# A change to a kernel

A Trainium2 kernel in raw Bass. Each change is traced through the code before it is run; then its result is given, and at the end why.

## The inputs

From the reference program:

~~~python
kernel_name = 'mk_gnn_resnorm_d2_gnn_r8_30dd6c'
~~~

The reference program's inputs, by name, type and shape:

~~~text
x: float32 [6250, 128]
src: int32 [106250]
dst: int32 [106250]
edge_attr_3: float32 [106250, 3]
edge_type_4: int32 [106250]
edge_weight: float32 [106250]
L0_gnn_W_up0: float32 [32, 32]
L0_gnn_W_up1: float32 [32, 32]
L0_gnn_mlp_w0: float32 [8, 64]
L0_gnn_mlp_b0: float32 [64]
L0_gnn_mlp_w1: float32 [64, 64]
L0_gnn_mlp_b1: float32 [64]
L0_gnn_mlp_w2: float32 [64, 128]
L0_gnn_mlp_b2: float32 [128]
L0_gnn_W_out0: float32 [64, 32]
L0_gnn_W_out1: float32 [64, 32]
L1_gnn_W1: float32 [4, 256, 128]
L1_gnn_b1: float32 [4, 128]
L1_gnn_W2: float32 [4, 128, 128]
L1_gnn_b2: float32 [4, 128]
L1_gnn_attn_w: float32 [4, 256]
L1_gnn_attn_b: float32 [4]
L1_gnn_w_ih: float32 [384, 128]
L1_gnn_w_hh: float32 [384, 128]
L1_gnn_b_ih: float32 [384]
L1_gnn_b_hh: float32 [384]
L1_gnn_ln_gamma: float32 [128]
L1_gnn_ln_beta: float32 [128]
~~~

## The kernel

This version passes the check below. Parts that the changes do not touch are left out, as marked.

~~~python
import concourse.bass as bass
from concourse import mybir
from concourse.alu_op_type import AluOpType as ALU
from contextlib import ExitStack
P = 128
N = 6250
E = 106250
H = 128
MUL = 32
NB = 8
T = 4
WIN = 32
TPS = 8
PPS = TPS // 2
SLOTS = 4
LEAD = 2
LEAD_LONG = 6
STEPS = -(-E // (P * TPS))
# ... lines 19 to 21 left out
NP = NT * P
NACC = NP + 16
# ... lines 24 to 26 left out
PW = H + 1
# ... lines 28 to 33 left out
UN = 2 * P
UNITS = 23
# ... lines 36 to 40 left out
END = NT - UN * UNITS // P
LAG = 3
# ... lines 43 to 47 left out
ROWS = -(-(STEPS + 2) // 16) * 16
# ... lines 49 to 77 left out
def build(nc, a, out):
    top = ExitStack()
    with top:
        m = Mem(nc, top)
        k = dict(
            acc=m.sb("acc", [P, T * NACC]),
            ident=m.sb("ident", [P, P]),
# ... lines 85 to 91 left out
            part=m.sb("part", [P, 1]), minus_half=m.sb("minus_half", [P, 2]),
# ... lines 93 to 95 left out
        dram = dict(
# ... lines 97 to 101 left out
            x1=nc.dram_tensor("x1_d", [NP, H], f32).ap(),
# ... lines 103 to 106 left out
        later = update_weights(nc, m)
        with ExitStack() as until_edges1:
            later.update(between_weights(nc, Mem(nc, until_edges1)))
            with ExitStack() as layer0:
                w = layer0_weights(nc, Mem(nc, layer0))
                nodes = node_views(k, later)
                left0 = leftover0(nc, a, k, dram, w, nodes)
                mlp = first_mlp(Mem(nc, layer0))
# ... lines 115 to 122 stand in the diff
        w1=m.sb("w1", [P, P]), b1=m.sb("b1", [P, 1]),
        w2=m.sb("w2", [P, 2 * P]),
        b2=m.sb("b2", [3, 4 * P], bf16), ones=m.sb("ones", [3, P], bf16),
# ... lines 126 to 137 left out
def layer0_silu(e, w, mlp, layer, value):
    mm, ok = (mlp["h1_mm"], mlp["h1_ok"]) if layer == 1 else (mlp["h2_mm"], mlp["h2_ok"])
    e.wait_ge(mm, value)
    e.activation(mlp[f"h{layer}"][:], mlp["ps_h"][:], ACT.Silu, bias=w[f"b{layer - 1}"][:]).then_inc(ok, 1)
# ... lines 142 to 152 left out
def update_weights(nc, m):
    return dict(
        w2=m.sb("w2_1", [P, T, H]), b2=m.sb("b2_1", [P, H]), w_ih=m.sb("w_ih", [P, 3 * H]),
        w_hh=m.sb("w_hh", [P, 3 * H]), b_ih=m.sb("b_ih", [P, 3]), b_hh=m.sb("b_hh", [P, 3]),
        gamma=m.sb("gamma", [P, H]), beta=m.sb("beta", [P, H]), w_q=m.sb("w_q", [P, T, PW]),
    )
def node_views(k, later):
    at = 2 * NACC0
    v = {}
    for name, n in (("sums", 2 * UN), ("x_in", UN), ("x1", UN), ("x1_t", UN), ("p_buf", 2 * T * PW), ("w_out", 2 * H), ("bias", T * PW // 2),
                    ("x_in_e", END * P), ("x1_e", END * P), ("x1_te", END * P), ("p_buf_e", END * T * PW)):
        v[name] = k["acc"][:, at:at + n]
        at = at + n
# ... lines 166 to 179 left out
def load_later(e, a, w, v, sem):
    pairs = []
    for c in range(3):
        rows = slice(MUL * c, MUL * (c + 1))
        pairs += [(w["out_a"][rows, :], a["W_out1"][MUL:2 * MUL, :]), (w["out_b"][rows, :], a["W_out1"][0:MUL, :])]
    pairs += [(w["out_a"][3 * MUL:P, :], a["W_out0"][0:MUL, :]), (w["out_b"][3 * MUL:P, :], a["W_out0"][MUL:2 * MUL, :])]
    for part, tab in enumerate((w["w_p"], w["w_q"])):
        rows = slice(H * part, H * (part + 1))
# ... lines 188 to 204 left out
def prepare(nc, a, k, dram, w, mlp):
    with ExitStack() as ctx:
        m = Mem(nc, ctx)
        acc = k["acc"]
        cols = SPC * HALF
        at = 2 * NACC0
# ... lines 211 to 224 left out
        rows, row = ROWS, TPS * P
# ... lines 226 to 237 left out
        XT, BANKS, OWN_TABS = GRP * P, 3, 5
        x_t = [w["gx"][:, u].rearrange("p t f -> p (t f)")[:, 0:XT] for u in range(SLOTS)]
# ... lines 240 to 255 left out
        len_ok, exp_ok, norm_ok, root_ok, hits_ok, count_ok, idx_ok = (m.sem(n) for n in (
# ... lines 257 to 260 left out
        def load_rows_t(e, g):
            e.dma_start(x_t[g], a["x_t"][:, g * XT:(g + 1) * XT]).then_inc(ld_x[g], 16)
        with nc.Block(no_gpsimd_drain=True) as block:
# ... lines 264 to 305 left out
            def _(e):
                def node_rows(g):
                    e.wait_ge(mm_ok, g + 1)
                    e.activation(tab[g], ps_m[:, g % 2, 0:GRP, :], ACT.Copy, scale=float(MUL) ** -0.5)\
                        .then_inc(tab_ok, 1)
# ... lines 311 to 408 left out
                own.did(e.tensor_scalar(full_r[:], k["part"][:], float(CH * P), float(CH * P - WIN), ALU.mult, ALU.add))
# ... lines 410 to 417 left out
                    own.then(e.tensor_scalar(b2_of[:, r:r + 1], k["part"][0:3, :], float(r), None, ALU.is_equal))
# ... lines 419 to 470 left out
                def node_rows(g):
                    e.wait_ge(ld_x[g], 16)
                    if g >= 2:
                        e.wait_ge(tab_ok, g - 1)
                    for t in range(GRP):
                        last = e.matmul(ps_m[:, g % 2, t, :], x_t[g][:, t * P:(t + 1) * P], w_up[:],
                                        start=True, stop=True)
                    last.then_inc(mm_ok, 1)
# ... lines 479 to 543 left out
    for bank in range(2):
        e.matmul(ps_w[:, 4 * bank:4 * bank + 4, :], w["ones"][:], w["b2"][:], start=True, stop=False)
    for t in range(PPS):
        last = e.matmul(ps_w[:, 2 * t:2 * t + 2, :], h2[:, t * P:(t + 1) * P], w["w2"][:], start=False,
                        stop=t % 2 == 1)
# ... lines 549 to 579 left out
def edges0(nc, a, k, dram, w, later, v, mlp, left):
    with ExitStack() as ctx:
# ... lines 582 to 586 left out
        stats, mv, rstd = m.sb("stats0", [P, END, 6]), m.sb("mv0", [P, END, 2]), m.sb("rstd0", [P, END])
# ... lines 588 to 593 left out
        used, half_ok, plain_ok, ws_ok, y_ok, own, sum_mm, acc_own = (
            m.sem(n) for n in ("used", "half_ok", "plain_ok", "ws_ok", "y_ok", "own0", "sum_mm", "acc_own"))
        later_ld, iota_ok, w_ok, w_own, sums_ok = (m.sem(n) for n in ("later_ld", "iota_ok", "w_ok", "w_own0",
                                                                                "sums_ok0"))
        o_mm, x_ld, x_used, own_x, var_ok, root_ok, x1_ok, t_mm, t_ok, p_mm, p_even, p_odd = (
            m.sem(n + "_0") for n in ("o_mm", "x_ld", "x_used", "own_x", "var_ok", "root_ok", "x1_ok",
                                      "t_mm", "t_ok", "p_mm", "p_even", "p_odd"))
# ... lines 601 to 606 left out
        acc = k["acc"][:, 0:2 * NACC0].rearrange("p (b n) -> p b n", b=2)
# ... lines 608 to 614 left out
        with nc.Block(no_gpsimd_drain=True) as block:
# ... lines 616 to 733 left out
                def root(value, tiles):
                    e.wait_ge(var_ok, value)
                    e.activation(rstd[:, tiles], rstd[:, tiles], ACT.Sqrt).then_inc(root_ok, 1)
# ... lines 737 to 918 left out
            def _(e):
# ... lines 920 to 929 left out
                def residual(x1, out, x_in, x_value, done, tiles):
                    e.wait_ge(o_mm, done + 2)
                    e.wait_ge(*x_value)
                    e.scalar_tensor_tensor(x1, out, 1.0 / ((2 * MUL) ** 0.5 * 16.0), x_in, ALU.mult, ALU.add)\
                        .then_inc(x_used, 1)
                    e.wait_ge(x_used, done + 2)
                    for t in range(tiles.start, tiles.stop):
                        last = e.bn_stats(stats[:, t, :], x1[:, t - tiles.start, :])
                    last.then_inc(own_x, 1)
                    e.wait_ge(own_x, done * OWN_X + 1)
                    e.sem_inc(gate_x, 1)
                    for t in range(tiles.start, tiles.stop):
                        last = e.bn_aggr(mv[:, t, :], stats[:, t, :])
                    last.then_inc(own_x, 1)
                    e.wait_ge(own_x, done * OWN_X + 2)
                    e.tensor_scalar(rstd[:, tiles], mv[:, tiles, 1], LN_EPS, None, ALU.add).then_inc(var_ok, 1)
                def normalise(x1, done, tiles):
                    e.wait_ge(root_ok, done + 1)
                    e.reciprocal(rstd[:, tiles], rstd[:, tiles]).then_inc(own_x, 1)
                    e.wait_ge(own_x, done * OWN_X + 3)
                    norm_apply(e, x1, x1, mv, rstd, tiles).then_inc(x1_ok, 1)
# ... lines 951 to 959 left out
                def weights():
# ... lines 961 to 965 left out
                    for c in range(3):
                        rows, cols = slice(MUL * c, MUL * (c + 1)), slice(MUL + c, MUL + c + 3 * (MUL - 1) + 1, 3)
                        e.tensor_copy(w_out[rows, 0, cols], later["out_a"][rows, :])
                        e.tensor_copy(w_out[rows, 1, cols], later["out_b"][rows, :])
                    rows = slice(3 * MUL, P)
# ... lines 971 to 975 left out
                        own_w.then(e.tensor_scalar(row_of[:, r:r + 1], k["part"][0:3, :], float(r), None, ALU.is_equal))
# ... lines 977 to 984 left out
                def last_part(part):
                    j, h, u, tiles = STEPS - 1, 1, SLOTS - 1, parts[part]
                    wt, x, mine = tiles_of(ps_w[:, h])[:, tiles], tiles_of(gx[:, u])[:, tiles], Part(msgs[h], tiles)
                    return (wt, x[:, :, 0, :], x[:, :, 1:4, :],
                            w["y"][:, j * TPS + tiles.start:j * TPS + tiles.stop, :], mine)
                def last_first(part):
                    wt, s, vec, y, mine = last_part(part)
# ... lines 992 to 995 left out
                    mine.vy_product(e, vec, y).then_inc(own, 1)
                    e.wait_ge(w_mm, STEPS)
                    mine.ws_product(e, wt, s).then_inc(ws_ok, 1)
                    mine.w0_product(e, wt, s)
                    mine.w2_product(e, wt, vec).then_inc(half_ok, 1)
                def last_second(part):
                    wt, s, vec, y, mine = last_part(part)
                    e.wait_ge(ws_ok, STEPS + part)
                    mine.all_components(e, y)
                    for c in (1, 2):
                        e.wait_ge(own, (STEPS - 1 + part) * 3 + c)
                        mine.dot_sum(e, c).then_inc(own, 1)
                    e.wait_ge(own, (STEPS - 1 + part) * 3 + 3)
                    mine.w3_product(e, wt).then_inc(plain_ok, 1)
                def messages(i, u, first=False, unit=False, before=False, whole=False):
                    j, h = i * SLOTS + u, u % 2
                    wt, x, mine = tiles_of(ps_w[:, h]), tiles_of(gx[:, u]), msgs[h]
                    s, vec, y = x[:, :, 0, :], x[:, :, 1:4, :], w["y"][:, bass.ds(j * TPS, TPS), :]
                    e.wait_ge(landed[u], i * (16 * TPS) + 16 * TPS)
                    mine.vy_product(e, vec, y).then_inc(own, 1)
                    e.wait_ge(w_mm, j + 1)
                    mine.ws_product(e, wt, s).then_inc(ws_ok, 1)
                    mine.w0_product(e, wt, s)
                    mine.w2_product(e, wt, vec).then_inc(half_ok, 1)
# ... lines 1020 to 1023 left out
                    mine.dot_sum(e, 1).then_inc(own, 1)
# ... lines 1025 to 1029 left out
                    mine.dot_sum(e, 2).then_inc(own, 1)
                    e.wait_ge(own, j * 3 + 3)
                    mine.w3_product(e, wt).then_inc(plain_ok, 1)
# ... lines 1033 to 1047 left out
                e.memset(k["acc"][:, KEY_AT:KEY_AT + TPS * P // 2], 0.0).then_inc(acc_own, 1)
# ... lines 1049 to 1074 left out
                flag = left.flag(e, "vector")
                for t in range(END):
                    e.wait_ge(p_mm, 4 * UNITS + 2 * t + 1)
                    e.tensor_copy(v["p_buf_e"][:, t, 0:HW], ends[2 * t][:, 0:HW]).then_inc(p_even, 1)
                left.run(e, "vector", flag)
class Turns:
# ... lines 1081 to 1084 left out
    def emit(self, e, name, plan, done=0, index=()):
        for x in plan:
            if isinstance(x[0], int):
# ... lines 1088 to 1091 left out
                done = done + count * size
            else:
                who, work = x
                if who == name:
                    e.wait_ge(self.turn, done + 1)
                    e.sem_inc(self.gate, 1)
                    work(e, index).then_inc(self.turn, 1)
                done = done + 1
class Left:
    def __init__(self, k, m, layer, plan):
        self.k, self.layer, self.turns = k, layer, Turns(m.sem("turn"), m.sem("turn_gate"))
        self.plan = [(who, lambda e, _: e.nop()) for who in ("gpsimd", "scalar", "tensor", "vector")] + plan
    def flag(self, e, name):
        flag = e.alloc_register(f"left{self.layer}_{name}")
        e.load([flag], self.k["n_left"][0:1, self.layer:self.layer + 1])
        return flag
    def run(self, e, name, flag):
        with e.If_ne(flag, 0):
            if name == "sync":
# ... lines 1111 to 1126 stand in the diff
    return e.nop()
def gather_all(e, idx, table, buf, sem):
    for t in range(TPS):
        e.indirect_dma_start(out=buf[:, t, :], out_offset=None, in_=table,
                             in_offset=bass.IndirectOffsetOnAxis(ap=idx[:, t:t + 1], axis=0)).then_inc(sem, 16)
def leftover0(nc, a, k, dram, w, v):
    with ExitStack() as ctx:
# ... lines 1134 to 1141 left out
        stats, mv, rstd = (m.sb(n + "_l", [P, c]) for n, c in (("stats", 6), ("mv", 2), ("rstd", 1)))
# ... lines 1143 to 1146 left out
        acc = k["acc"][:, 0:2 * NACC0].rearrange("p (b n) -> p b n", b=2)
# ... lines 1148 to 1176 left out
        def add(e, index):
            at = acc[:, :, bass.ds(index[1] * P, P)]
# ... lines 1179 to 1190 left out
        def root(e, index):
            e.preload_act_table(ACT.Sqrt)
            return e.activation(rstd[:], rstd[:], ACT.Sqrt)
# ... lines 1194 to 1199 left out
        def store(e, index):
            nodes = bass.ds(index[0] * P, P)
            e.dma_start(dram["x1"][nodes, :], x_row[:]).then_inc(out_l, 16)
            e.dma_start(dram["x1_t"][:, nodes], x1_t[:]).then_inc(out_l, 16)
# ... lines 1204 to 1236 left out
def leftover1(nc, a, k, dram, w, out):
    with ExitStack() as ctx:
# ... lines 1239 to 1248 left out
        acc = k["acc"][:].rearrange("p (t n) -> p t n", t=T)
        x_t, agg, gate_r, gate_z, cand, diff, x_row, row = (m.sb(n + "_r", [P, P]) for n in (
            "x_t", "agg", "gate_r", "gate_z", "cand", "diff", "x_row", "row"))
        b_rz, stats, mv, rstd = (m.sb(n + "_r", [P, c]) for n, c in (("b_rz", 2), ("stats", 6), ("mv", 2), ("rstd", 1)))
# ... lines 1253 to 1286 left out
        def add(e, index):
            at = acc[:, :, bass.ds(index[1] * P, P)]
# ... lines 1289 to 1292 left out
        def load_nodes(e, index):
            nodes = bass.ds(index[0] * P, P)
            e.dma_start(x_t[:], dram["x1_t"][:, nodes]).then_inc(in_r, 16)
            e.dma_start(x_row[:], dram["x1"][nodes, :]).then_inc(in_r, 16)
            return arrived(e, in_r, index[0] * 32 + (STEPS * 48 + 32), nop)
        def node_sums(e, index):
            nodes = bass.ds(index[0] * P, P)
# ... lines 1300 to 1315 left out
        def root(e, index):
            e.preload_act_table(ACT.Sqrt)
            return e.activation(rstd[:], rstd[:], ACT.Sqrt)
# ... lines 1319 to 1331 left out
        every_node = [
# ... lines 1333 to 1336 left out
            ("vector", lambda e, _: e.scalar_tensor_tensor(cand[:], ps_g[:, 2 * P:3 * P], w["b_hh"][:, 2:3], gate_r[:],
                                                           ALU.add, ALU.mult)),
            product(cand, cand, ps_g[:, 3 * P:4 * P], ALU.add),
            ("scalar", lambda e, _: e.activation(cand[:], cand[:], ACT.Tanh, bias=w["b_ih"][:, 2:3])),
            ("vector", differ), product(diff, diff, gate_z, ALU.mult), product(diff, diff, cand, ALU.add),
            ("tensor", lambda e, _: e.transpose(ps_g[:, 0:P], diff[:], k["ident"][:])),
            ("vector", lambda e, _: e.tensor_copy(row[:], ps_g[:, 0:P])),
            *norm,
            product(row, row, w["gamma"], ALU.mult), product(row, row, x_row, ALU.add),
            product(row, row, w["beta"], ALU.add),
# ... lines 1347 to 1353 stand in the diff
            ("vector", lambda e, _: e.tensor_tensor(sc_t[:], sc_t[:], spread(score[:], 2, T), ALU.mult)),
            ("scalar", hidden),
            (NT, [("vector", match), ("vector", match_type), ("tensor", sums), ("vector", add)]),
        ]), (NT, every_node)])
def norm_apply(e, x, out, mv, rstd, tiles):
    for t in range(tiles.start, tiles.stop):
# ... lines 1360 to 1366 stand in the diff
        NQ = len(groups)
        idx, idx_in = k["idx1"], k["idx_in1"]
# ... lines 1369 to 1377 left out
        ps_e = m.ps("ps_e", [P, NQ, 512])
# ... lines 1379 to 1381 left out
        iota, part = ps_row[:, 2 * PPS * WIN:2 * PPS * WIN + P], ps_row[:, 3 * P:3 * P + 1]
# ... lines 1383 to 1385 left out
        (used, hot_ok, hx_ok, e_mm, pre_ok, score_ok, hid_ok, sc_ok, sum_mm, acc_own, score_own, zero_ok) = (
            m.sem(n + "_1") for n in ("used", "hot_ok", "hx_ok", "e_mm", "pre_ok", "score_ok", "hid_ok",
                                      "sc_ok", "sum_mm", "acc_own", "score_own", "zero_ok"))
        w2, b2, w_ih, w_hh, b_ih, b_hh, gamma, beta = (later[n] for n in (
# ... lines 1390 to 1407 left out
        stats, mv, rstd = m.sb("stats_v", [P, 6, 6]), m.sb("mv_v", [P, 6, 2]), m.sb("rstd_v", [P, 6])
        ps_u = m.ps("ps_v", [P, 2, 512])
        (b_ok, a_mm, a_ok, rz_mm, rz_ok, hi_mm, cand_ok, tanh_ok, new_ok, n_mm, mid_ok, xt_ld, xt_used, xr_ld, xr_used,
         y_ok, y_st, own_f, own_n, var_ok, root_ok, rec_ok, res_ok, end_f, end_n, end_var, end_root) = (
            m.sem(n + "_v") for n in ("b_ok", "a_mm", "a_ok", "rz_mm", "rz_ok", "hi_mm", "cand_ok", "tanh_ok", "new_ok",
# ... lines 1413 to 1415 left out
        acc = k["acc"][:].rearrange("p (t n) -> p t n", t=T)
        x1_g = dram["x1"].rearrange("(t p) f -> p t f", p=P)
        out_g = out.rearrange("(t p) f -> p t f", p=P)
        REST = ((UNITS, UN), (UNITS + 1, NP - (UNITS + 1) * UN))
        OWN_F, OWN_N = 3, 6
        usual = dict(places(unit_area, UN), sums=ps_u[:, 0], gates=ps_u[:, 1], rows=ps_u[:, 1], at=0, own_f=own_f, own_n=own_n,
                     var_ok=var_ok, root_ok=root_ok)
        spare = [gp[:, u].rearrange("p t f -> p (t f)") for u in range(2)]
        before_rest = dict(usual, rows=ps_e[:, 2])
        first_rest = dict(usual, at=2, **{name: spare[1][:, c * UN:(c + 1) * UN] for c, name in enumerate(("x_t",))},
                          **{name: spare[1][:, c * UN:(c + 1) * UN].rearrange("p (b f) -> p b f", f=H)
                             for c, name in ((1, "x_row"), (2, "mid"))})
        last_rest = dict(places(spare[0], P), sums=ps_e[:, 0], gates=ps_e[:, 1], rows=ps_e[:, 1], at=4, own_f=end_f, own_n=end_n,
                         var_ok=end_var, root_ok=end_root)
        iota_ok = m.sem("iota_ok1")
# ... lines 1431 to 1436 stand in the diff
                    e.dma_start(win[:, h, p, :], dram["q_tab"][bass.ds(start * T, P), :]).then_inc(win_in[h], 16)
            def load_row(e, j, h):
# ... lines 1439 to 1442 left out
            @block.sync
            def _(e):
# ... lines 1445 to 1494 left out
                def load_x_t(g, n, z):
                    e.dma_start(z["x_t"][:, 0:n], dram["x1_t"][:, bass.ds(g * UN, n)]).then_inc(xt_ld, 16)
                def load_x_row(g, n, z):
                    e.dma_start(z["x_row"][:, 0:n // P, :], x1_g[:, bass.ds(g * (UN // P), n // P), :]).then_inc(xr_ld, 16)
                def store(g, n, z):
                    e.wait_ge(y_ok, g + 1)
                    e.dma_start(out_g[:, bass.ds(g * (UN // P), n // P), :], z["mid"][:, 0:n // P, :]).then_inc(y_st, 16)
                for s in (xt_used, xr_used):
                    e.sem_inc(s, 1)
                e.sem_inc(y_st, 16)
                e.wait_ge(xt_used, 1)
                load_x_t(0, UN, usual)
                e.wait_ge(xr_used, 1)
                load_x_row(0, UN, usual)
                with e.Fori(1, UNITS) as g:
                    e.wait_ge(xt_used, g + 1)
                    load_x_t(g, UN, usual)
                    store(g - 1, UN, usual)
                    e.wait_ge(xr_used, g + 1)
                    load_x_row(g, UN, usual)
                for (g, n), z, u in zip(REST, (first_rest, last_rest), (1, 0)):
# ... lines 1516 to 1532 stand in the diff
                    e.wait_ge(idx_in[u], 16)
                    e.sem_inc(gate, 1)
                    gather_step(e, idx, dram["p_tab"], gp, landed, u)
                gather_loop(e, idx, idx_in, dram["p_tab"], gp, landed, used, gate, landed[SLOTS - 1])
                def root(g, n, c, z):
# ... lines 1538 to 1549 stand in the diff
                def rows(j, h):
                    for q, mine in enumerate(groups):
                        e.wait_ge(pre_ok, j * NQ + (q + 1))
                        e.activation(score[:, h, mine], hid[:, h, mine, H], ACT.Sigmoid).then_inc(score_ok, 1)
                        e.wait_ge(score_ok, j * NQ + (q + 1))
                        for t in range(mine.start, mine.stop):
# ... lines 1556 to 1558 left out
                def copy_sums(g, n, z=usual):
                    e.wait_ge(a_mm, g + 1)
                    e.activation(z["agg"][:, 0:n], z["sums"][:, 0:n], ACT.Copy).then_inc(a_ok, 1)
                def gates(g, n, z=usual):
                    e.wait_ge(rz_mm, g + 1)
                    for c, to in enumerate((z["gate_r"], z["gate_z"])):
                        e.activation(to[:, 0:n], z["gates"][:, c * UN:c * UN + n], ACT.Sigmoid, bias=b_rz[:, c:c + 1])\
                            .then_inc(rz_ok, 1)
# ... lines 1567 to 1572 stand in the diff
                    e.activation(rstd[:, 0:2], rstd[:, 0:2], ACT.Sqrt).then_inc(root_ok, 1)
                    e.preload_act_table(ACT.Sigmoid)
                def table_out(c, s):
# ... lines 1576 to 1588 left out
                def steps(i, unit, before, first=False, last=False, table=False):
                    for u in range(SLOTS):
# ... lines 1591 to 1600 left out
                        if not last or u < SLOTS - 2:
                            e.wait_ge(e_mm, i * (NQ * SLOTS) + (NQ * u + NQ))
# ... lines 1603 to 1637 left out
                (g, n), (g2, n2) = REST
                copy_sums(g, n, first_rest)
                gates(g, n, first_rest)
                copy_sums(g2, n2, last_rest)
# ... lines 1642 to 1647 stand in the diff
                    mine = groups[q]
                    for t in range(mine.start, mine.stop):
                        at = (t - mine.start) * PW
                        last = e.matmul(ps_e[:, q, at:at + PW], hot_x[:, h, t, :], win[:, h, t // 2, :],
                                        start=True, stop=True)
                    last.then_inc(e_mm, 1)
                def node_sums(g, n, steps_done, z=usual):
                    nodes = bass.ds(g * UN, n)
                    e.wait_ge(acc_own, steps_done * PPS + 1)
                    e.wait_ge(score_own, steps_done * PPS + 1)
                    if z is not last_rest:
                        e.wait_ge(cand_ok, g + 1)
                    for t in range(T):
                        e.matmul(z["sums"][:, 0:n], w2[:, t, :], acc[:, t, nodes], start=t == 0, stop=False)
                    e.matmul(z["sums"][:, 0:n], b2[:], k["acc_s"][:, nodes], start=False, stop=True).then_inc(a_mm, 1)
                def node_gates(g, n, z=usual):
                    e.wait_ge(a_ok, g + 1)
                    e.wait_ge(xt_ld, g * 16 + 16)
                    if z is usual:
                        e.wait_ge(mid_ok, g + 1)
                    for c in range(2):
                        to = z["gates"][:, c * UN:c * UN + n]
                        e.matmul(to, w_ih[:, c * H:(c + 1) * H], z["agg"][:, 0:n], start=True, stop=False)
                        last = e.matmul(to, w_hh[:, c * H:(c + 1) * H], z["x_t"][:, 0:n], start=False, stop=True)
                    last.then_inc(rz_mm, 1)
                def node_candidates(g, n, z=usual):
# ... lines 1674 to 1679 stand in the diff
                        last = e.transpose(z["rows"][:, b * P:(b + 1) * P], z["diff"][:, b * P:(b + 1) * P], k["ident"][:])
                    last.then_inc(n_mm, 1)
# ... lines 1682 to 1688 left out
                def steps(i, unit, before, table=False, final=False):
                    for u in range(SLOTS):
                        h, j = u % 2, i * SLOTS + u
                        if not final or u < SLOTS - 1:
                            e.wait_ge(hx_ok, j + 2)
                            e.wait_ge(win_in[1 - h], i * (16 * PPS * SLOTS // 2) + 16 * PPS * (u // 2 + 1 + h))
                            for q in range(NQ):
                                e.wait_ge(pre_ok, i * (NQ * SLOTS) + (NQ * u + q + 1))
                                receivers(1 - h, q)
                        else:
                            node_sums(*REST[0], STEPS - 1, first_rest)
                        if table:
                            q_table(i, u + AHEAD, 0)
                        if before and u == 0:
                            node_rows(i - (LAG + 1), UN)
# ... lines 1704 to 1706 left out
                            node_gates(i - LAG, UN)
                        if unit and u == 2:
# ... lines 1709 to 1714 stand in the diff
                                         start=t % 2 == 0, stop=t % 2 == 1)
                        if table:
# ... lines 1717 to 1733 left out
                for q in range(NQ):
# ... lines 1735 to 1741 left out
                steps(LAG, True, False)
                with e.Fori(LAG + 1, LOOPS - 1) as i:
# ... lines 1744 to 1757 stand in the diff
                    e.wait_ge(row_in[h], value)
                    e.tensor_tensor(hot_x[:, h].rearrange("p t n -> p (t n)"), key_row[:, h, :],
# ... lines 1760 to 1768 left out
                def adds(j, h):
                    starts = run_starts(e, k, j, regs)
                    e.wait_ge(sum_mm, j + 1)
                    for p in range(PPS):
                        at = acc[:, :, bass.ds(starts[p], WIN)]
                        mine = slice(WIN * p, WIN * p + T)
# ... lines 1775 to 1779 left out
                        e.tensor_tensor(at_s, at_s, ps_s[mine, h, p, :], ALU.add).then_inc(score_own, 1)
# ... lines 1781 to 1785 left out
                def edge_rows(i, u, before, clear=False, final=False):
# ... lines 1787 to 1792 left out
                    for q, mine in enumerate(groups):
                        n = mine.stop - mine.start
                        e.wait_ge(e_mm, j * NQ + (q + 1))
                        e.tensor_tensor(hid[:, h, mine, :], ps_e[:, q, 0:n * PW].rearrange("p (t n) -> p t n", t=n),
                                        gp[:, u, mine, :], ALU.add).then_inc(pre_ok, 1)
                    if not final or u < SLOTS - 2:
# ... lines 1799 to 1801 left out
                    e.wait_ge(pre_ok, j * NQ + NQ)
                    e.sem_inc(used, 1)
                    if clear:
# ... lines 1805 to 1811 stand in the diff
                        one_hot(bass.ds(j * TPS + TPS, TPS), 1 - h)
                    e.wait_ge(score_ok, j * NQ + NQ)
                    e.wait_ge(hot_ok, j + 1)
                    for n in range(2):
# ... lines 1816 to 1825 stand in the diff
                    for b in range(n // P):
                        last = e.bn_aggr(mv[:, c + b, :], stats[:, c + b, :])
                    last.then_inc(z["own_n"], 1)
# ... lines 1829 to 1840 stand in the diff
                    return last
                def candidate(g, n, z=usual):
                    own, cand, sums = z["own_f"], z["cand"], z["sums"]
                    e.wait_ge(rz_ok, g * 2 + 2)
# ... lines 1845 to 1851 stand in the diff
                    e.wait_ge(tanh_ok, g + 1)
                    e.wait_ge(xt_ld, g * 16 + 16)
                    e.tensor_tensor(diff[:, 0:n], x_t[:, 0:n], cand[:, 0:n], ALU.subtract).then_inc(own, 1)
                    e.tensor_tensor(cand[:, 0:n], cand[:, 0:n], x_t[:, 0:n], ALU.add).then_inc(xt_used, 1)
                    e.wait_ge(own, done + 2)
                    e.tensor_tensor(diff[:, 0:n], diff[:, 0:n], z["gate_z"][:, 0:n], ALU.mult).then_inc(own, 1)
                    e.wait_ge(own, done + 3)
                    e.wait_ge(xt_used, g + 2)
# ... lines 1860 to 1874 stand in the diff
                    e.wait_ge(own, done + 4)
                    e.tensor_tensor(rows, rows, z["x_row"][:, 0:n // P, :], ALU.add).then_inc(xr_used, 1)
# ... lines 1877 to 1885 stand in the diff
                            adds(STEPS - 2, 0)
                        edge_rows(i, u, not first or u > 0, first and u == 1, last)
                        if first and u == 0:
                            clear_first(0, CH)
                        if before and u == 0:
                            new_rows(i - (LAG + 1), UN)
                        if before and u == 1:
                            residual(i - (LAG + 1), UN)
# ... lines 1894 to 1901 left out
                e.tensor_copy(part, k["part"][:]).then_inc(iota_ok, 1)
# ... lines 1903 to 1909 left out
                sums0 = k["acc"][:, 0:2 * NACC0].rearrange("p (b n) -> p b n", b=2)
# ... lines 1911 to 1916 left out
                    steps(i, False, False, False)
                steps(LAG, False, True, False)
# ... lines 1919 to 1941 stand in the diff
    from concourse.bass_utils import run_bass_kernel_spmd
    arrays = lay_out(np, inputs)
# ... lines 1944 to 1989 left out
~~~

## The check

Each version is built for the chip and then run in the instruction-level simulator with its race detector on. The run must end, and the outputs must be finite and agree with the reference within bounds. A version can fail by a data race, a semaphore race, a deadlock, NaN or inf, wrong values, a read of memory that it has not written, or a refusal by the build. The simulator fills memory that was never written with NaN and refuses most reads of bytes that still belong to an earlier tile. The race detector takes semaphore waits and drains, with what follows from them, as order. Queue order serves between TensorE's matmuls and transposes, except in the row-tile case below; on another engine it does not order a compute instruction's write after an earlier compute instruction's read, whatever the distance. It also counts as data races, when nothing orders them, two engines on one PSUM bank and 32-partition quadrant, reads included; two matmuls from different row tiles of one tiling mode into one bank and quadrant; and two Pool instructions in which different Q7 cores both read or both write the same 16 partitions, the cores being counted from each operand's start partition. A wait on an engine's compute instruction covers its earlier compute instructions. Most reads of SBUF or PSUM bytes last written under another tensor's name are refused, padding included.

## Change 1, to the kernel above

~~~diff
--- before.py
+++ after.py
@@ -115,8 +115,8 @@
                 prepare(nc, a, k, dram, dict(w, b2_1=later["b2"]), mlp)
                 edges0(nc, a, k, dram, w, later, nodes, mlp, left0)
         k["acc_s"] = m.sb("acc_s", [P, NACC])
-        edges1(nc, k, dram, later, nodes, out)
-        leftover1(nc, a, k, dram, later, out)
+        left1 = leftover1(nc, a, k, dram, later, out)
+        edges1(nc, k, dram, later, nodes, out, left1)
 def layer0_weights(nc, m):
     return dict(
         w0=m.sb("w0", [2 * NB, P]), b0=m.sb("b0", [P, 1]),
@@ -1111,16 +1111,6 @@
                 e.wait_ge(self.k["last_st"], 32)
                 e.sem_inc(self.turns.turn, 1)
             self.turns.emit(e, name, self.plan)
-def run_if_left(nc, k, m, layer, plan):
-    left = Left(k, m, layer, plan)
-    with nc.Block(no_gpsimd_drain=True) as block:
-        def part(name):
-            def run(e):
-                left.run(e, name, left.flag(e, name))
-            return run
-        for name, where in (("sync", block.sync), ("gpsimd", block.gpsimd), ("scalar", block.scalar),
-                            ("tensor", block.tensor), ("vector", block.vector)):
-            where(part(name))
 def arrived(e, sem, value, turn_nop):
     e.wait_ge(sem, value)
     e.sem_inc(turn_nop, 1)
@@ -1347,7 +1337,7 @@
             *norm,
             ("sync", store),
         ]
-        run_if_left(nc, k, m, 1, [("gpsimd", lambda e, _: e.memset(k["acc"][:], 0.0)),
+        return Left(k, m, 1, [("gpsimd", lambda e, _: e.memset(k["acc"][:], 0.0)),
                                   ("vector", lambda e, _: e.memset(k["acc_s"][:], 0.0)), (STEPS, [
             ("sync", load), ("gpsimd", gather), ("vector", add_rows),
             ("scalar", lambda e, _: e.activation(score[:], gp[:, :, H], ACT.Sigmoid)),
@@ -1360,7 +1350,7 @@
         last = e.tensor_scalar(out[:, t, :], x[:, t, :], mv[:, t, 0:1], rstd[:, t:t + 1],
                                ALU.subtract, ALU.mult)
     return last
-def edges1(nc, k, dram, later, nodes, out):
+def edges1(nc, k, dram, later, nodes, out, left):
     with ExitStack() as ctx:
         m = Mem(nc, ctx)
         groups = (slice(0, 3), slice(3, 6), slice(6, TPS))
@@ -1431,6 +1421,8 @@
         minus_half = k["minus_half"]
         def own_count(g, z):
             return 0 if z is last_rest else g
+        def own_f_count(g, z):
+            return own_count(g, z) * OWN_F - (1 if z is first_rest else 0)
         with nc.Block(no_gpsimd_drain=True) as block:
             def load_windows(e, regs, j, h):
                 for p, start in enumerate(run_starts(e, k, j, regs)):
@@ -1516,17 +1508,17 @@
                     e.wait_ge(used, SLOTS + STEPS - SLOTS + u + 1)
                     e.wait_ge(xt_ld, 16 * g)
                     load_x_t(g, n, z)
-                    e.wait_ge(xr_ld, 16 * g)
-                    load_x_row(g, n, z)
+                flag = left.flag(e, "sync")
                 store(UNITS - 1, UN, usual)
                 for (g, n), z in zip(REST, (first_rest, last_rest)):
                     store(g, n, z)
                 e.wait_ge(xt_ld, 16 * (UNITS + 2))
-                e.wait_ge(xr_ld, 16 * (UNITS + 2))
-                e.wait_ge(y_st, 16 * (UNITS + 3))
+                e.wait_ge(xr_ld, 16 * UNITS)
                 for h in range(2):
                     e.wait_ge(win_in[h], 16 * PPS * (STEPS // 2))
                     e.wait_ge(row_in[h], 16 * (STEPS // 2))
+                e.wait_ge(y_st, 16 * (UNITS + 3))
+                left.run(e, "sync", flag)
             @block.gpsimd
             def _(e):
                 for u in range(SLOTS):
@@ -1538,12 +1530,9 @@
                     mine = rstd[:, z["at"]:z["at"] + n // P]
                     e.wait_ge(z["var_ok"], own_count(g, z) * 2 + (c + 1))
                     e.tensor_tensor(mine, mine, minus_half[:, 0:n // P], ALU.pow).then_inc(z["root_ok"], 1)
-                (g, n), (g2, n2) = REST
                 for c in range(2):
-                    root(g - 1, UN, c, before_rest)
-                for c in range(2):
-                    root(g, n, c, first_rest)
-                    root(g2, n2, c, last_rest)
+                    root(UNITS - 1, UN, c, before_rest)
+                left.run(e, "gpsimd", left.flag(e, "gpsimd"))
             @block.scalar
             def _(e):
                 regs = start_registers(e, "window_a")
@@ -1567,6 +1556,10 @@
                 def candidate(g, n, z=usual):
                     e.wait_ge(cand_ok, g + 2)
                     e.activation(z["cand"][:, 0:n], z["cand"][:, 0:n], ACT.Tanh, bias=b_ih[:, 2:3]).then_inc(tanh_ok, 1)
+                def end_root(g, n, c, z):
+                    mine = rstd[:, z["at"]:z["at"] + n // P]
+                    e.wait_ge(z["var_ok"], own_count(g, z) * 2 + (c + 1))
+                    e.activation(mine, mine, ACT.Sqrt).then_inc(z["root_ok"], 1)
                 def root(g, c):
                     e.preload_act_table(ACT.Sqrt)
                     e.wait_ge(var_ok, g * 2 + (c + 1))
@@ -1642,6 +1635,12 @@
                 candidate(g, n, first_rest)
                 gates(g2, n2, last_rest)
                 candidate(g2, n2, last_rest)
+                e.preload_act_table(ACT.Sqrt)
+                flag = left.flag(e, "scalar")
+                for c in range(2):
+                    end_root(g, n, c, first_rest)
+                    end_root(g2, n2, c, last_rest)
+                left.run(e, "scalar", flag)
             @block.tensor
             def _(e):
                 def receivers(h, q):
@@ -1674,6 +1673,24 @@
                     e.matmul(z["sums"][:, 0:n], w_hh[:, 2 * H:3 * H], z["x_t"][:, 0:n], start=True, stop=True)
                     e.matmul(z["sums"][:, UN:UN + n], w_ih[:, 2 * H:3 * H], z["agg"][:, 0:n], start=True, stop=True)\
                         .then_inc(hi_mm, 1)
+                def rest_rows(g, n, z):
+                    e.wait_ge(tanh_ok, g + 1)
+                    e.wait_ge(xt_ld, g * 16 + 16)
+                    if z is before_rest:
+                        e.wait_ge(pre_ok, STEPS * NQ)
+                    for b in range(n // P):
+                        mine = slice(b * P, (b + 1) * P)
+                        e.matmul(z["rows"][:, UN + b * P:UN + (b + 1) * P], z["x_t"][:, mine], k["ident"][:],
+                                 start=True, stop=False)
+                        e.matmul(z["rows"][:, UN + b * P:UN + (b + 1) * P], k["ident"][:], beta[:],
+                                 start=False, stop=True)
+                    for b in range(n // P):
+                        mine = slice(b * P, (b + 1) * P)
+                        for c, part in enumerate(("x_t", "cand", "diff")):
+                            if b == 0 and c == 2:
+                                e.wait_ge(new_ok, g + 1)
+                            last = e.matmul(z["rows"][:, mine], z[part][:, mine], k["ident"][:], start=c == 0, stop=c == 2)
+                    last.then_inc(n_mm, 1)
                 def node_rows(g, n, z=usual):
                     e.wait_ge(new_ok, g + 1)
                     for b in range(n // P):
@@ -1709,6 +1726,8 @@
                             node_candidates(i - LAG, UN)
                         e.wait_ge(hot_ok, j + 1)
                         for q, mine in enumerate(groups):
+                            if final and u == SLOTS - 1 and q == NQ - 1:
+                                rest_rows(UNITS - 1, UN, before_rest)
                             e.wait_ge(hid_ok, i * (NQ * SLOTS) + (NQ * u + q + 1))
                             for t in range(mine.start, mine.stop):
                                 e.matmul(ps_g[:, h, t // 2, :], hid[:, h, t, 0:H], hot[:, h, t, :],
@@ -1744,14 +1763,15 @@
                     steps(i, True, True)
                 steps(LOOPS - 1, True, True, final=True)
                 (g, n), (g2, n2) = REST
-                node_rows(g - 1, UN, before_rest)
                 node_gates(g, n, first_rest)
                 node_candidates(g, n, first_rest)
                 node_sums(g2, n2, STEPS, last_rest)
                 node_gates(g2, n2, last_rest)
                 node_candidates(g2, n2, last_rest)
-                node_rows(g, n, first_rest)
-                node_rows(g2, n2, last_rest)
+                flag = left.flag(e, "tensor")
+                rest_rows(g, n, first_rest)
+                rest_rows(g2, n2, last_rest)
+                left.run(e, "tensor", flag)
             @block.vector
             def _(e):
                 def rows_hot(h, value):
@@ -1805,7 +1825,7 @@
                         clear_first(CH, AHEAD)
                         e.wait_ge(zero_ok, 5)
                     if final and u == SLOTS - 1:
-                        blend(i - LAG, UN)
+                        rest_blend(i - LAG, UN, before_rest)
                     elif before:
                         adds(j - 1, 1 - h)
                     if not final or u < SLOTS - 1:
@@ -1816,10 +1836,51 @@
                         last = e.tensor_tensor(sc[:, n, :, 0:T], hot_t[:, h, n::2, :],
                                                spread(score[:, h, n::2], 2, T), ALU.mult)
                     last.then_inc(sc_ok, 1)
-                def moments(g, n, at, z):
+                def rest_blend(g, n, z):
+                    own, done, cand, diff, x_t = z["own_f"], own_f_count(g, z), z["cand"], z["diff"], z["x_t"]
+                    e.wait_ge(tanh_ok, g + 1)
+                    e.wait_ge(xt_ld, g * 16 + 16)
+                    e.tensor_tensor(diff[:, 0:n], x_t[:, 0:n], cand[:, 0:n], ALU.subtract).then_inc(own, 1)
+                    e.wait_ge(own, done + 2)
+                    e.tensor_tensor(diff[:, 0:n], diff[:, 0:n], z["gate_z"][:, 0:n], ALU.mult).then_inc(new_ok, 1)
+                def rest_moments(g, n, z):
+                    e.wait_ge(n_mm, g + 1)
+                    moments(g, n, 0, z, z["rows"][:, 0:n].rearrange("p (b f) -> p b f", f=H))
+                def scaled(g, n, z):
+                    c, rows = z["at"], z["rows"][:, 0:n].rearrange("p (b f) -> p b f", f=H)
+                    for b in range(n // P):
+                        last = e.scalar_tensor_tensor(z["mid"][:, b, :], rows[:, b, :], mv[:, c + b, 0:1], gamma[:],
+                                                      ALU.subtract, ALU.mult)
+                    last.then_inc(z["own_n"], 1)
+                def rest_residual(g, n, by_pool, z):
+                    c, done = z["at"], own_count(g, z) * OWN_N
+                    x_rows = z["rows"][:, UN:UN + n].rearrange("p (b f) -> p b f", f=H)
+                    inverse_root(g, 0, by_pool, z)
+                    e.wait_ge(z["own_n"], done + 3)
+                    for b in range(n // P):
+                        last = e.scalar_tensor_tensor(z["mid"][:, b, :], z["mid"][:, b, :], rstd[:, c + b:c + b + 1],
+                                                      x_rows[:, b, :], ALU.mult, ALU.add)
+                    last.then_inc(z["own_n"], 1)
+                    e.wait_ge(z["own_n"], done + 4)
+                    moments(g, n, 4, z, z["mid"])
+                def inverse_root(g, at, by_pool, z):
+                    e.wait_ge(z["root_ok"], own_count(g, z) * 2 + (at + 1))
+                    if not by_pool:
+                        c, n = z["at"], 1 if z is last_rest else 2
+                        e.reciprocal(rstd[:, c:c + n], rstd[:, c:c + n]).then_inc(rec_ok, 1)
+                        rest_rec = 2 * UNITS - 2 + 2 * at + (2 if z is last_rest else 1)
+                        e.wait_ge(rec_ok, rest_rec)
+                def rest_result(g, n, by_pool, z):
+                    c = z["at"]
+                    inverse_root(g, 1, by_pool, z)
+                    for b in range(n // P):
+                        last = e.tensor_scalar(z["mid"][:, b, :], z["mid"][:, b, :], mv[:, c + b, 0:1],
+                                               rstd[:, c + b:c + b + 1], ALU.subtract, ALU.mult)
+                    last.then_inc(y_ok, 1)
+                def moments(g, n, at, z, rows):
                     done, c = own_count(g, z) * OWN_N + at, z["at"]
                     for b in range(n // P):
-                        last = e.bn_stats(stats[:, c + b, :], z["mid"][:, b, :])
+                        last = e.bn_stats(stats[:, c + b, :], rows[:, b, :])
                     last.then_inc(z["own_n"], 1)
                     e.wait_ge(z["own_n"], done + 1)
                     e.sem_inc(gate_v, 1)
@@ -1829,12 +1890,11 @@
                     e.wait_ge(z["own_n"], done + 2)
                     e.tensor_scalar(rstd[:, c:c + n // P], mv[:, c:c + n // P, 1], LN_EPS, None, ALU.add)\
                         .then_inc(z["var_ok"], 1)
-                def normalise(g, n, at, by_pool, z):
+                def normalise(g, n, at, z):
                     c = z["at"]
                     e.wait_ge(z["root_ok"], own_count(g, z) * 2 + (at + 1))
-                    if not by_pool:
-                        e.reciprocal(rstd[:, 0:2], rstd[:, 0:2]).then_inc(rec_ok, 1)
-                        e.wait_ge(rec_ok, g * 2 + (at + 1))
+                    e.reciprocal(rstd[:, 0:2], rstd[:, 0:2]).then_inc(rec_ok, 1)
+                    e.wait_ge(rec_ok, g * 2 + (at + 1))
                     for b in range(n // P):
                         last = e.tensor_scalar(z["mid"][:, b, :], z["mid"][:, b, :], mv[:, c + b, 0:1],
                                                rstd[:, c + b:c + b + 1], ALU.subtract, ALU.mult)
@@ -1845,7 +1905,7 @@
                     e.wait_ge(hi_mm, g + 1)
                     e.scalar_tensor_tensor(cand[:, 0:n], sums[:, 0:n], b_hh[:, 2:3], z["gate_r"][:, 0:n], ALU.add,
                                            ALU.mult).then_inc(own, 1)
-                    e.wait_ge(own, own_count(g, z) * OWN_F + 1)
+                    e.wait_ge(own, own_f_count(g, z) + 1)
                     e.tensor_tensor(cand[:, 0:n], cand[:, 0:n], sums[:, UN:UN + n], ALU.add).then_inc(cand_ok, 1)
                 def blend(g, n, z=usual):
                     own, done, cand, diff, x_t = z["own_f"], own_count(g, z) * OWN_F, z["cand"], z["diff"], z["x_t"]
@@ -1860,15 +1920,14 @@
                     e.tensor_tensor(diff[:, 0:n], diff[:, 0:n], cand[:, 0:n], ALU.add).then_inc(new_ok, 1)
                 def new_rows(g, n, z=usual):
                     e.wait_ge(n_mm, g + 1)
-                    if z is usual or z is before_rest:
-                        e.wait_ge(y_st, g * 16 + 16)
+                    e.wait_ge(y_st, g * 16 + 16)
                     e.tensor_copy(z["mid"][:, 0:n // P, :], z["rows"][:, 0:n].rearrange("p (b f) -> p b f", f=H))\
                         .then_inc(mid_ok, 1)
                     e.wait_ge(mid_ok, g + 2)
-                    moments(g, n, 0, z)
-                def residual(g, n, z=usual, by_pool=False):
+                    moments(g, n, 0, z, z["mid"])
+                def residual(g, n, z=usual):
                     rows, own, done = z["mid"][:, 0:n // P, :], z["own_n"], own_count(g, z) * OWN_N
-                    normalise(g, n, 0, by_pool, z).then_inc(own, 1)
+                    normalise(g, n, 0, z).then_inc(own, 1)
                     e.wait_ge(own, done + 3)
                     e.tensor_tensor(rows, rows, spread(gamma[:], 1, n // P), ALU.mult).then_inc(own, 1)
                     e.wait_ge(xr_ld, g * 16 + 16)
@@ -1877,9 +1936,9 @@
                     e.wait_ge(xr_used, g + 2)
                     e.tensor_tensor(rows, rows, spread(beta[:], 1, n // P), ALU.add).then_inc(res_ok, 1)
                     e.wait_ge(res_ok, g + 1)
-                    moments(g, n, 4, z)
-                def result(g, n, z=usual, by_pool=False):
-                    normalise(g, n, 1, by_pool, z).then_inc(y_ok, 1)
+                    moments(g, n, 4, z, z["mid"])
+                def result(g, n, z=usual):
+                    normalise(g, n, 1, z).then_inc(y_ok, 1)
                 def steps(i, first, unit, before, last=False):
                     for u in range(SLOTS):
                         if last and u == SLOTS - 1:
@@ -1919,23 +1978,29 @@
                 with e.Fori(LAG + 1, LOOPS - 1) as i:
                     steps(i, False, True, True)
                 steps(LOOPS - 1, False, True, True, last=True)
+                (g, n), (g2, n2) = REST
+                e.wait_ge(y_st, g * 16)
+                rest_moments(g - 1, UN, before_rest)
+                scaled(g - 1, UN, before_rest)
                 adds(STEPS - 1, 1)
                 for s in (acc_own, score_own):
                     e.wait_ge(s, STEPS * PPS + 1)
-                (g, n), (g2, n2) = REST
-                new_rows(g - 1, UN, before_rest)
                 candidate(g, n, first_rest)
-                residual(g - 1, UN, before_rest, True)
+                rest_residual(g - 1, UN, True, before_rest)
                 candidate(g2, n2, last_rest)
-                blend(g, n, first_rest)
-                result(g - 1, UN, before_rest, True)
-                blend(g2, n2, last_rest)
-                new_rows(g, n, first_rest)
-                new_rows(g2, n2, last_rest)
-                residual(g, n, first_rest, True)
-                residual(g2, n2, last_rest, True)
-                result(g, n, first_rest, True)
-                result(g2, n2, last_rest, True)
+                rest_blend(g, n, first_rest)
+                rest_result(g - 1, UN, True, before_rest)
+                rest_blend(g2, n2, last_rest)
+                flag = left.flag(e, "vector")
+                rest_moments(g, n, first_rest)
+                scaled(g, n, first_rest)
+                rest_moments(g2, n2, last_rest)
+                scaled(g2, n2, last_rest)
+                rest_residual(g, n, False, first_rest)
+                rest_residual(g2, n2, False, last_rest)
+                rest_result(g, n, False, first_rest)
+                rest_result(g2, n2, False, last_rest)
+                left.run(e, "vector", flag)
 def kernel(**inputs):
     import numpy as np
     import concourse.bacc as bacc
~~~

### Trace

1. Hunks in order.
 - `leftover1` is built before `edges1` and returns a `Left`. `run_if_left` goes.
 - New `own_f_count`.
 - Sync: no `x_row` loads for REST, `xr_ld` end wait 16*UNITS, `left.run` at the end.
 - Pool: `root` only for unit 22.
 - ACT: `end_root` (Sqrt on `rstd[2:4]`, `rstd[4:5]`).
 - PE: `rest_rows` sums x_t, cand and diff in `rows[0:n]`, and x plus beta in `rows[UN:UN+n]`; unit 22 moves into the last step, in `ps_e[:,2]`.
 - DVE: `rest_blend`, `rest_moments`, `scaled`, `rest_residual`, `inverse_root`, `rest_result`; new tail order.

2. Constants. STEPS = 104, so 26 loops; NT = 49, NP = 6272. REST = (23, 256), (24, 128). At i = 25, `i - LAG` = 22 and `i - (LAG+1)` = 21.

3. Is the algebra kept? The old blend made (x-cand)*z + cand + x. Now `diff` = (x-cand)*z and PE adds x_t, cand and diff, each as `lhsT` against `ident`, which gives node rows of the same sum. `e.matmul(..., k["ident"][:], beta[:])` adds beta to x, since `beta` was already used row by row against every partition. Then (row-mean)*gamma, times rstd, plus x+beta: the same normalised residual, reordered.

4. `own_f`. Usual units add 3: candidate, subtract, multiply. Units 0..21 give 66. Unit 22: `candidate` waits 67, `rest_blend` waits 68, and its multiply goes to `new_ok`. The total is 68 = 23*3-1, which is `own_f_count` for first_rest: waits 69 and 70. last_rest uses `end_f`: waits 1 and 2. These agree.

5. `own_n`. Moments give 1, 2; `scaled` 3; the residual 4; moments at 4 give 5, 6. Unit 22 goes 132 to 138, first_rest 138 to 144, last_rest 0 to 6 on `end_n`. `scaled` reads `mv` after `wait_ge(z["own_n"], done + 2)`. The next `bn_aggr` overwrites `mv` after the wait for done+3, and the write of `rstd` in the next `moments` comes after done+4. No hazard is left.

6. `rec_ok`. Units 0..21 leave 44. `rest_rec` = 44 + 2*at + 1 or 2: first 45, last 46, first 47, last 48, in the call order residual, residual, result, result. Correct.

7. `root_ok`. ACT leaves 44; Pool gives 45 and 46 after `var_ok` 45, 46. ACT's `end_root` for first_rest waits `var_ok` 47, which DVE raises only after `rest_result` of unit 22 waited for 46. Two engines increment, but in order. ACT's order first, last, first, last matches DVE's production of variances, so no cycle arises.

8. Can the moved `rest_rows(22)` lock? PE, in the last step before q = 2, waits `tanh_ok` 23, `pre_ok` 312 and `new_ok` 23. DVE raises `pre_ok` 312 after `e_mm` 312, whose receivers PE ran one trip earlier. Then `rest_blend` needs `tanh_ok` 23, at the place where the old blend needed it. ACT's call of candidate 22 is in left-out lines, yet `sc_ok` of the last step already depended on that tanh, so it cannot follow the last `sum_mm`. No visible cycle.

9. PSUM. Unit 22 writes `ps_e[:,2]`; its last DVE reader is covered by `pre_ok` 312, and no receivers remain. The open groups in `ps_g` pair t even and odd; q = 2 starts at t = 6, so none is open there, and the bank is another one. Inside `rows`, each group is contiguous from start to stop. A later start clears bits, not data, by the Trainium skill's PSUM page, so finished x rows survive.

10. first_rest rows share `ps_u[:,1]` with gates, and last_rest rows share `ps_e[:,1]`. ACT's `gates` precede its `candidate`, and PE waits `tanh_ok`, so those reads are over. DVE reads rows only after `n_mm` g+1, and nothing writes those banks later. DVE's candidate reads are in `ps_u[:,0]` and `ps_e[:,0]`.

11. Does dropping the third add and the `xt_used` wait expose cand, diff or gates? `candidate(23)` rewrites usual `cand` after `rest_moments(22)` waited `n_mm` 23, when PE has read it. `gate_z` is rewritten by ACT after `rz_mm` 24, which follows PE's wait on `new_ok` 23, thus the multiply. `diff` is rewritten after `n_mm` 23 too. Sync's last usual load, g = 22, needs `xt_used` 23 = 1 + 22 blends. All are closed.

12. Removed row waits. Load 22 of `x_row` waits `xr_used` 23 = 1 + residuals 0..21. It lands unread, and sync waits 16*23. `mid` of unit 22 is written after `wait_ge(y_st, g * 16)` = 368 = 16 + 22 stores. Store 22 cannot start before `y_ok` 23, so no other increment meets the wait. The end wait 16*26 = 16 + 25 stores.

13. first_rest `mid` lies in `gp` slot 1: its last readers raised `pre_ok`, which DVE waited for in `edge_rows`. It is written by `scaled` before any read. `x_row` there is never read now.

14. Operands. `scaled` has one PSUM input, `rows`, with SBUF `gamma`; `rest_residual` has SBUF `mid` and PSUM `x_rows`. The one-PSUM-input limit of the Trainium skill's PSUM page holds. Matmul operands are SBUF and outputs are at most 128 columns within a bank.

15. `Left`. `leftover1` closes its own `ExitStack` before `edges1` allocates, so buffers may overlap and space does not grow; semaphore lifetimes are in left-out lines. `leftover0` is likewise built first and run in `edges0`. If the flag is nonzero, every engine first takes turns behind sync's end waits. `n_left` comes from an earlier block. Whether the drawn input leaves any windows over is not shown.

16. Weighing. The counts, bank reuse and buffer reuse all close. The riskiest access is PE's write of unit 22's rows into `ps_e[:,2]` amid the last step, closed by `e.wait_ge(pre_ok, STEPS * NQ)`. What remains is hidden `Left` resource reuse. A pass is expected.

Verdict before the run: it passes the check (chance of passing: 84 in 100).

### Result

The version passed the check. It also gave the right result on a Trainium2 chip.

## Why change 1 passed

A near version failed with a data race:

~~~text
PsumBankConflict: PSUM bank conflict (core 0): PE WRITE(ps_e) and the earlier DVE READ(ps_e) both use PSUM bank 2, partitions 0-31, and nothing orders them: the earlier instruction is DVE instruction #3641 and engine PE is only synchronized with DVE instructions through #3640.
Prior Instruction I-11342 : DVE TensorTensor wait:S[e_mm_1]>=312 out=[dt.float32@hid_set+1806:[[2064, 128], [1, 258]]] in=[dt.float32@ps_e_set+1024:[[1536, 128], [1, 258]], dt.float32@gp_set+3870:[[4128, 128], [1, 258]]] op=AluOpType.add  update:S[pre_ok_1]++1
[cut]
~~~

From that version to this one (the hunks that bear on the fault; 4 others are left out):

~~~diff
--- before.py
+++ after.py
@@ -1675,8 +1677,6 @@
                     e.wait_ge(tanh_ok, g + 1)
                     e.wait_ge(xt_ld, g * 16 + 16)
-                    if z is first_rest:
-                        e.wait_ge(cand_ok, g + 2)
-                    if z is last_rest:
-                        e.wait_ge(cand_ok, g + 2)
+                    if z is before_rest:
+                        e.wait_ge(pre_ok, STEPS * NQ)
                     for b in range(n // P):
                         mine = slice(b * P, (b + 1) * P)
~~~

The easiest place to break is the early PE work for unit 22. In the last step, before `q == NQ - 1`, `rest_rows(UNITS - 1, UN, before_rest)` writes `ps_e[:, 2]`, the bank from which DVE makes the last edge sums. The line that keeps it right is `e.wait_ge(pre_ok, STEPS * NQ)`, that is 104 * 3 = 312.

The near version lacks that wait. Before its x-row matmuls stood only `tanh_ok` 23, `xt_ld` and two `cand_ok` waits for other areas; `new_ok` came after them. The message names DVE TensorTensor I-11342, waiting `e_mm_1` >= 312, reading `ps_e_set+1024` (3 banks of 512, so bank 2) and raising `pre_ok_1`. PE was synchronised only through #3640, one short of #3641. The PE instruction is cut from the message; likely it is the first x-row matmul into `z["rows"][:, UN + b * P:...]`.

The deciding rule is that PE and DVE may not use one PSUM bank and quadrant unordered. It comes from the message and from the Trainium skill's PSUM page. In the kernel before the change, `node_rows` first waited for `new_ok` 23. DVE raised that in `blend`, after its own `e.wait_ge(pre_ok, j * NQ + NQ)`, so the read was already over.

The trace in hindsight. The forecast was right. Step 9 decided it: it names bank 2, its last DVE reader and `pre_ok` 312, exactly the pair in the near version's message. Step 8 shows that this wait cannot lock, since the receivers for the last step run one trip earlier. The counts recompute: `own_f` 66, 68, 70; `own_n` 132, 138, 144; `rec_ok` 44 to 48; `y_st` 368 and 416. Step 8 leaned on left-out ACT lines for tanh of unit 22, and step 15 on left-out `Left` resources; the pass shows no lock and no refusal there. Whether the drawn input ever takes the leftover branch stays open.

To carry over. When PE work that reuses a PSUM bank is moved ahead of the semaphore wait that used to precede it, find the bank's last reader on another engine and check that a wait that covers that read, on the reader's own increment or, say, on that of a later compute instruction of its engine, stands before the first matmul, not only before a later one.
